# A change to a kernel

A Trainium2 kernel in raw Bass. Each change is traced through the code before it is run; then its result is given, and at the end why.

## The inputs

From the reference program:

~~~python
kernel_name = 'mk_lm_tower_d1_tok_ids768_r4_c03f96'
~~~

The reference program's inputs, by name, type and shape:

~~~text
x: int32 [8, 256]
mask_BS_f1_0: float32 [8, 256]
L0_tok_W3: float32 [64, 5, 3]
L0_tok_W5: float32 [64, 5, 5]
L0_tok_W7: float32 [64, 5, 7]
L0_tok_ln_gamma: float32 [192]
L0_tok_ln_beta: float32 [192]
L0_attn_Wq: float32 [192, 256]
L0_attn_Wk: float32 [192, 256]
L0_attn_Wv: float32 [192, 256]
L0_attn_Wo: float32 [256, 192]
L0_attn_Wg: float32 [192, 192]
L0_ffn_router_w: float32 [192, 8]
L0_ffn_w_gate: float32 [8, 192, 192]
L0_ffn_w_up: float32 [8, 192, 192]
L0_ffn_w_down: float32 [8, 192, 192]
L0_ffn_ws_gate: float32 [192, 768]
L0_ffn_ws_up: float32 [192, 768]
L0_ffn_ws_down: float32 [768, 192]
L0_ffn_sg_w: float32 [192, 1]
L0_ffn_sg_b: float32 [1]
~~~

## The kernel

This version passes the check below. Parts that the changes do not touch are left out, as marked.

~~~python
from contextlib import ExitStack
import concourse.bass as bass
import numpy as np
from concourse import mybir
F32 = mybir.dt.float32
F32R = mybir.dt.float32r
I32 = mybir.dt.int32
U32 = mybir.dt.uint32
ALU = mybir.AluOpType
AX = mybir.AxisListType
ACT = mybir.ActivationFunctionType
AX = mybir.AxisListType
P = 128
B, S, D = 8, 256, 192
TILES = B * S // P
GROUPS = 4
GT = TILES // GROUPS
GN = GT * P
D1 = D - P
HEADS, HD = 4, 64
TAPS, CLS = 7, 5
WIN = TAPS * CLS
EXPERTS, HID = 8, 192
SLOTS = 2 * TILES + EXPERTS - 1
LANES = 3
ROUNDS = SLOTS // LANES
SHARED = 768
HTILES = SHARED // P
CHUNK = 2 * HID
CHUNKS = EXPERTS + 2 * SHARED // CHUNK
ROUTER = 32
WIN_LO = 64
UROWS = WIN_LO + WIN
def pieces(xt, blocks, cols, tok):
    for a, b in ((0, 0), (1, 0), (0, 1), (2, 2), (2, 3)):
        yield xt[:, a, tok], blocks[:, b, cols]
def tower(nc, windows, classes, conv_w, tok_mask, gamma, beta, w_qk, w_vg, w_o, ident_in, w_gu, w_dn, w_sdn,
          w_router, gate_bias, counting, out):
    ctx = ExitStack()
    with ctx:
        def sb(name, shape, dt=F32):
            return ctx.enter_context(nc.sbuf_tensor(name, shape, dt))
        def sem(name):
            return ctx.enter_context(nc.semaphore(name))
        sorted_x = nc.dram_tensor("sorted_x", [SLOTS * P, D], F32, kind="Internal").ap()
        sorted_y = nc.dram_tensor("sorted_y", [SLOTS * P, D], F32, kind="Internal").ap()
        bank = [ctx.enter_context(nc.psum_tensor(f"bank{i}", [P, 512], F32)) for i in range(8)]
        h = sb("h", [P, TILES, D])
        ident = sb("ident", [P, P])
        stat = sb("stat", [P, 3, GT, 6])
        mv = sb("mv", [P, 3, GT, 2])
        var_eps = sb("var_eps", [P, 3, GT])
        rstd = sb("rstd", [P, 2, GT])
        mean3 = sb("mean3", [P, TILES])
        rstd3 = sb("rstd3", [P, TILES])
        half_neg = sb("half_neg", [P, GT])
        zero = sb("zero", [P, D])
        wgu = sb("wgu", [P, 4, CHUNKS * CHUNK], F32R)
        stage = sb("stage", [P, LANES, 2, CHUNK])
        count = sb("count", [P, P + TILES + EXPERTS + SLOTS])
        below, steps = count[:, 0:P], count[:, P:P + TILES]
        desc, slot_no = count[:, P + TILES:P + TILES + EXPERTS], count[:, P + TILES + EXPERTS:]
        ones = sb("ones", [P, P])
        raw_r = sb("raw_r", [P, 2, ROUTER])
        wr = sb("wr", [P, 4, ROUTER], F32R)
        gb = sb("gb", [P, 1])
        half_gb = sb("half_gb", [P, 1])
        early = ExitStack()
        def sa(name, shape, dt=F32):
            return early.enter_context(nc.sbuf_tensor(name, shape, dt))
        xn = sa("xn", [P, GT, D])
        xt = sa("xt", [P, 3, GN], F32R)
# ... lines 73 to 76 left out
        onehot = sa("onehot", [UROWS, GN], F32R)
        cls = sa("cls", [P, 1])
        cw = sa("cw", [UROWS, D])
        cwr = sa("cwr", [UROWS, D], F32R)
        msk = sa("msk", [P, TILES])
        gam = sa("gam", [P, D])
        bet = sa("bet", [P, D])
        emb = sa("emb", [P, GT, D])
        raw_flat = stage[:, :, :, :].rearrange("p a b c -> p (a b c)")
# ... lines 86 to 115 left out
        run = sb("run", [P, 2, EXPERTS + TILES, EXPERTS])
        wide = sb("wide", [P, EXPERTS, TILES])
        ends = sb("ends", [P, 3, 4 + EXPERTS])
        at_slot = sb("at_slot", [1, SLOTS, EXPERTS])
        expert_f = sb("expert_f", [1, SLOTS, 1])
        expert = sb("expert", [1, SLOTS], I32)
        pos_f = sb("pos_f", [P, 2, TILES])
        pos = sb("pos", [P, 2, TILES], I32)
        sg = sb("sg", [P, 2, GN])
        hid = sb("hid", [P, HTILES, GN])
        xs = sb("xs", [P, 2, LANES, D])
        xst = sb("xst", [P, 3, LANES * P], F32R)
        sgs = sb("sgs", [P, LANES, HID])
        hs = sb("hs", [P, LANES, HID])
        hsT = sb("hsT", [P, 2, LANES * P])
        ys = sb("ys", [P, LANES, D])
        back = [x3, wgu[:, 0, 0:TILES * D].bitcast(F32).rearrange("p (t d) -> p t d", d=D)]
        s_win0 = sem("s_win0")
        s_win = sem("s_win")
        s_small = sem("s_small")
        s_aw = sem("s_aw")
        s_idn = sem("s_idn")
        s_const = sem("s_const")
        s_passed = sem("s_passed")
        s_mean = sem("s_mean")
        s_oh = sem("s_oh")
        s_cwr = sem("s_cwr")
        s_whi = sem("s_whi")
        s_wlo = sem("s_wlo")
        s_conv = sem("s_conv")
        s_emb = sem("s_emb")
        s_bn = [sem(f"s_bn{k}") for k in range(3)]
        s_mv = [sem(f"s_mv{k}") for k in range(3)]
        s_ve = [sem(f"s_ve{k}") for k in range(3)]
        s_rs = [sem(f"s_rs{k}") for k in range(3)]
        s_gam = sem("s_gam")
        s_h0 = sem("s_h0")
        s_xn = sem("s_xn")
        s_T = sem("s_T")
        s_hi = sem("s_hi")
        s_lo = sem("s_lo")
        s_proj = sem("s_proj")
        s_act = sem("s_act")
# ... lines 159 to 212 left out
        s_ys = sem("s_ys")
        s_st = [sem(f"s_st{j}") for j in range(LANES)]
        s_back = [sem(f"s_back{t}") for t in range(TILES)]
        s_sum = sem("s_sum")
        s_out = sem("s_out")
        def wait(eng, s, value):
            if not isinstance(value, int) or value > 0:
                eng.wait_ge(s, value)
        def wait_apart(eng, s, value):
            eng.wait_ge(s, value)
            eng.sem_inc(s_passed, 1)
        def down_bank(j):
            return bank[4][:, 0:D] if j == 2 else bank[7][:, j * D:(j + 1) * D]
        def gate_of(g, t):
            return gt[:, bass.ds(g % 2, 1), t, :]
        def tile_of(x, g, t):
            return x[:, bass.ds(g * GT + t, 1)]
        block = ctx.enter_context(nc.Block())
        @block.sync
        def _(sp):
            sp.dma_start(ids[:, 0, :], windows[:, 0:GN]).then_inc(s_win0, 16)
            sp.dma_start(cls[:, :], classes).then_inc(s_small, 16)
            sp.dma_start(msk[:, :], tok_mask).then_inc(s_small, 16)
            sp.dma_start(raw_qk, w_qk).then_inc(s_aw, 16)
            sp.dma_start(raw_vg, w_vg).then_inc(s_aw, 16)
            sp.dma_start(wo[:, :, :], w_o).then_inc(s_idn, 16)
            sp.dma_start(ids[:, 1, :], windows[:, GN:2 * GN]).then_inc(s_win, 16)
            sp.dma_start(count[:, :], counting).then_inc(s_cst, 16)
            sp.dma_start(raw_r[:, :, :], w_router).then_inc(s_cst, 16)
            sp.dma_start(gb[:, :], gate_bias).then_inc(s_cst, 16)
            sp.wait_ge(s_const, 1)
            sp.dma_start(sorted_x.rearrange("(s p) d -> p s d", p=P),
                         zero[:, :].unsqueeze(1).to_broadcast([P, SLOTS, D])).then_inc(s_zx, 16)
            sp.wait_ge(s_wlo, 2)
            for g in range(GROUPS):
                if g in (1, 2):
                    sp.wait_ge(s_oh, g)
                    sp.wait_ge(s_win, 16 * g)
                    sp.dma_start(ids[:, (g + 1) % 2, :], windows[:, (g + 1) * GN:(g + 2) * GN]).then_inc(s_win, 16)
                for j in range(LANES):
                    if g:
                        sp.wait_ge(s_glo, LANES * (g - 1) + j + 1)
                    sp.dma_start(stage[:, j, :, :], w_gu[:, LANES * g + j, :, :]).then_inc(s_wst[j], 16)
            sp.wait_ge(s_res, TILES)
            sp.dma_start(wsdn[:, :, :], w_sdn).then_inc(s_wdn, 16)
            sp.dma_start(wdn[:, :, :, :], w_dn).then_inc(s_wdn, 16)
            def load(i, odd):
                for j in range(LANES):
                    sp.dma_start(xs[:, odd, j, :], sorted_x[bass.ds((i * LANES + j) * P, P), :]
                                 ).then_inc(s_xl[odd * LANES + j], 16)
            def store(i):
                for j in range(LANES):
                    sp.wait_ge(s_ys, LANES * i + j + 1)
                    sp.dma_start(sorted_y[bass.ds((i * LANES + j) * P, P), :], ys[:, j, :]).then_inc(s_st[j], 16)
            sp.wait_ge(s_scat, 16 * 2 * TILES)
            load(0, 0)
            load(1, 1)
            sp.wait_ge(s_xT, 1)
            load(2, 0)
            with sp.Fori(0, (ROUNDS - 3) // 2) as n:
                for k in range(2):
                    sp.wait_ge(s_xT, 2 * n + k + 2)
                    load(2 * n + k + 3, 1 - k)
                    store(2 * n + k)
            for i in range(ROUNDS - 3, ROUNDS):
                store(i)
            for t in range(TILES):
                sp.wait_ge(s_sum, 2 * t + 2)
                sp.wait_ge(s_shr, t + 1)
                sp.dma_start(out[:, t * D:(t + 1) * D], h[:, t, :]).then_inc(s_out, 16)
            sp.wait_ge(s_out, 16 * TILES)
        @block.gpsimd
        def _(pool):
            pool.memset(zero[:, :], 0.0).then_inc(s_const, 1)
            pool.memset(half_neg[:, :], -0.5).then_inc(s_const, 1)
            pool.memset(qz[:, :, :], 0.0).then_inc(s_const, 1)
            def rsqrt(k, g):
                pool.wait_ge(s_ve[k], g + 1)
                out = rstd[:, k, :] if k < 2 else rstd3[:, bass.ds(g * GT, GT)]
                pool.tensor_tensor(out, var_eps[:, k, :], half_neg[:, :], ALU.pow).then_inc(s_rs[k], 1)
            def affine(g, n):
                wait_apart(pool, s_ev, 8 * g + n + 1)
                diag = sT[:, n % 4, :].rearrange("p (b q) -> p b q", q=P)[:, 0::2, :]
                pool.affine_select(out=diag, in_=diag, compare_op=ALU.is_ge, fill=0.0, base=0,
                                   pattern=[[0, 2], [1, P]], channel_multiplier=-1).then_inc(s_mask, 1)
            def low_chunk(g, j):
                pool.wait_ge(s_ghi, LANES * g + j + 1)
                at = bass.ds((LANES * g + j) * CHUNK, CHUNK)
                pool.tensor_tensor(wgu[:, 1::2, at], stage[:, j, :, :], wgu[:, 0::2, at].bitcast(F32),
                                   ALU.subtract).then_inc(s_glo, 1)
            def attention(g, before, more):
                if before:
                    for j in range(LANES):
                        low_chunk(g - 1, j)
                if more:
                    rsqrt(0, g + 1)
                for n in range(8):
                    affine(g, n)
                    if n == 3 and more:
                        rsqrt(1, g + 1)
                    if n == 5 and before:
                        rsqrt(2, g - 1)
            pool.wait_ge(s_const, 2)
            rsqrt(0, 0)
            pool.memset(vp[:, :, :, :], 1.0).then_inc(s_const, 1)
            pool.memset(ones[:, :], 1.0).then_inc(s_const, 1)
            pool.wait_ge(s_whi, 2)
            pool.tensor_tensor(wvg[:, 1::2, :], raw_vg, wvg[:, 0::2, :].bitcast(F32), ALU.subtract).then_inc(s_wlo, 1)
            rsqrt(1, 0)
            attention(0, False, True)
            with pool.Fori(1, GROUPS - 1) as g:
                attention(g, True, True)
            attention(GROUPS - 1, True, False)
            rsqrt(2, GROUPS - 1)
            for j in range(LANES):
                low_chunk(GROUPS - 1, j)
            pool.wait_ge(s_zx, 16)
            pool.wait_ge(s_pos, 1)
            for t in range(TILES):
                for k in range(2):
                    pool.indirect_dma_start(out=sorted_x, out_offset=bass.IndirectOffsetOnAxis(
                        ap=pos[:, k, t:t + 1].bitcast(U32), axis=0), in_=x3[:, t, :], in_offset=None,
                        bounds_check=SLOTS * P - 1, oob_is_err=True).then_inc(s_scat, 16)
            for j in range(LANES):
                pool.wait_ge(s_st[j], 16 * ROUNDS)
            for t in range(TILES):
                for k in range(2):
                    pool.indirect_dma_start(out=back[k][:, t, :], out_offset=None, in_=sorted_y,
                                            in_offset=bass.IndirectOffsetOnAxis(
                        ap=pos[:, k, t:t + 1].bitcast(U32), axis=0),
                        bounds_check=SLOTS * P - 1, oob_is_err=True).then_inc(s_back[t], 16)
        @block.scalar
        def _(act):
            act.dma_start(cw[:, :], conv_w).then_inc(s_small, 16)
            act.dma_start(gam[:, :], gamma).then_inc(s_small, 16)
            act.dma_start(bet[:, :], beta).then_inc(s_small, 16)
            act.dma_start(ident[:, :], ident_in).then_inc(s_idn, 16)
            def embed(g):
                for t in range(GT):
                    if t % 2 == 0:
                        act.wait_ge(s_conv, 2 * g + t // 2 + 1)
                    act.activation(emb[:, t, :], bank[t // 2][:, (t % 2) * D:(t % 2 + 1) * D], ACT.Copy,
                                   scale=msk[:, bass.ds(g * GT + t, 1)]).then_inc(s_emb, 1)
            def high(g):
                act.wait_ge(s_T, g + 1)
                act.activation(xt[:, 0, :], bank[0][:, :], ACT.Copy).then_inc(s_hi, 1)
                act.activation(xt[0:D1, 2, :], bank[1][0:D1, :], ACT.Copy).then_inc(s_hi, 1)
            def feature_parts(g):
                for m in range(4):
                    act.wait_ge(s_proj, 8 * g + m + 1)
                    wait(act, s_phi, 6 * g + (-2, 0, 1, 3)[m])
                    act.activation(xp1[:, m % 2, :], bank[2 + m % 2][:, :], ACT.Copy, bias=1.0).then_inc(s_act, 1)
                    act.activation(ex[:, m % 2, :], bank[2 + m % 2][:, :], ACT.Exp).then_inc(s_act, 1)
            def values_gates(g):
                for t in range(GT):
                    act.wait_ge(s_proj, 8 * g + 5 + t)
                    b = bank[2 + t % 2]
                    v = vp[:, t, :, :].rearrange("p (a b) c -> p a (b c)", b=2)
                    for odd in range(2):
                        act.activation(v[:, :, 3 * HD * odd:3 * HD * odd + HD],
                                       b[:, 0:256].rearrange("p (a b c) -> p a b c", a=2, b=2)[:, :, odd, :],
                                       ACT.Copy).then_inc(s_vg, 1)
                    act.activation(gate_of(g, t)[:, 0, :], b[:, 256:448], ACT.Tanh, scale=0.5).then_inc(s_vg, 1)
            def heads(g, more):
                for n in range(8):
                    act.wait_ge(s_sc, 8 * g + n + 1)
                    if n >= 4:
                        act.wait_ge(s_pv, 8 * g + n - 3)
                    act.activation(sT[:, n % 4, :], bank[4 + n % 2][:, 0:384], ACT.Copy).then_inc(s_ev, 1)
                    if n >= 3 and n % 2:
                        numerators(g, n // 2 - 1)
                    if n == 6 and more:
                        high(g + 1)
                    if n in (1, 3, 5):
                        high_chunk(g, n // 2)
                numerators(g, 3)
            def numerators(g, hd):
                act.wait_ge(s_pv, 8 * g + 2 * hd + 2)
                act.activation(numden[:, hd, :], bank[6 + hd % 2][:, :], ACT.Copy).then_inc(s_nd, 1)
            def high_chunk(g, j):
                act.wait_ge(s_wst[j], 16 * g + 16)
                act.activation(wgu[:, 0::2, bass.ds((LANES * g + j) * CHUNK, CHUNK)], stage[:, j, :, :],
                               ACT.Copy).then_inc(s_ghi, 1)
            def attention(g, more):
                feature_parts(g)
                if more:
                    embed(g + 1)
                values_gates(g)
                heads(g, more)
            act.wait_ge(s_small, 80)
            embed(0)
            act.wait_ge(s_aw, 32)
            act.activation(wqk[:, 0::2, :], raw_qk[:, :, :], ACT.Copy).then_inc(s_whi, 1)
            act.activation(wvg[:, 0::2, :], raw_vg[:, :, :], ACT.Copy).then_inc(s_whi, 1)
            high(0)
            act.wait_ge(s_const, 5)
            attention(0, True)
            with act.Fori(1, GROUPS - 1) as g:
                attention(g, True)
            attention(GROUPS - 1, False)
            act.wait_ge(s_cst, 48)
            act.activation(wr[:, 0::2, :], raw_r[:, :, :], ACT.Copy).then_inc(s_wr, 1)
            act.activation(half_gb[:, :], gb[:, :], ACT.Copy, scale=0.5).then_inc(s_wr, 1)
            def high3(g):
                act.wait_ge(s_T3, g + 1)
                tok = slice(g * GN, (g + 1) * GN)
                act.activation(x3t[:, 0, tok], bank[0][:, :], ACT.Copy).then_inc(s_hi3, 1)
                act.activation(x3t[0:D1, 2, tok], bank[1][0:D1, :], ACT.Copy).then_inc(s_hi3, 1)
            def logits(g):
                act.wait_ge(s_lgT, g + 1)
                if g >= 2:
                    act.wait_ge(s_lg, g - 1)
                act.activation(lgT[:, g % 2, :], bank[2 + g % 2][0:ROUTER, :], ACT.Copy).then_inc(s_lgc, 1)
# ... lines 426 to 431 left out
            act.wait_ge(s_diff, 1)
            act.activation(prob[:, :, :], tmp[:, :, :], ACT.Exp).then_inc(s_exp, 1)
            act.activation(one[:, :, 0], lg[:, :, EXPERTS], ACT.Tanh, bias=half_gb[:, 0:1], scale=0.5).then_inc(s_exp, 1)
            def shared(g, first, behind):
                for m in range(first, behind):
                    act.wait_ge(s_sgu, HTILES * g + m + 1)
                    wait(act, s_hid, HTILES * g + m - 1)
                    act.activation(sg[:, m % 2, :], bank[2 + 2 * (m % 2)][:, :], ACT.Silu).then_inc(s_sg, 1)
# ... lines 440 to 442 left out
            def high_rows(i):
                act.wait_ge(s_xT, i + 1)
                act.activation(xst[:, 0, :], bank[0][:, 0:LANES * P], ACT.Copy).then_inc(s_xhi, 1)
                act.activation(xst[0:D1, 2, :], bank[1][0:D1, 0:LANES * P], ACT.Copy).then_inc(s_xhi, 1)
            def gate(i, j):
                act.wait_ge(s_gu, LANES * i + j + 1)
                act.activation(sgs[:, j, :], bank[2 + j][:, 0:HID], ACT.Silu).then_inc(s_si, 1)
            def results(i):
                for j in range(LANES):
                    act.wait_ge(s_dn, LANES * i + (2, 2, 3)[j])
                    if not isinstance(i, int) or i:
                        act.wait_ge(s_st[j], 16 * i)
                    act.activation(ys[:, j, :], down_bank(j), ACT.Copy).then_inc(s_ys, 1)
            def round_(i, before, more):
                gate(i, 0)
                gate(i, 1)
                gate(i, 2)
                if more:
                    high_rows(i + 1)
                if before:
                    results(i - 1)
                act.wait_ge(s_hT, i + 1)
                act.activation(hsT[:, 0, :], bank[5][:, 0:LANES * P], ACT.Copy).then_inc(s_hTc, 1)
                act.activation(hsT[0:HID - P, 1, :], bank[6][0:HID - P, 0:LANES * P], ACT.Copy).then_inc(s_hTc, 1)
            high_rows(0)
            round_(0, False, True)
            with act.Fori(1, ROUNDS - 1) as i:
                round_(i, True, True)
            round_(ROUNDS - 1, True, False)
            results(ROUNDS - 1)
            shared(2, 2, HTILES)
            shared(3, 0, HTILES)
        @block.vector
        def _(dve):
            def make_onehot(g):
                dve.tensor_scalar(onehot[:, :], ids[:, bass.ds(g % 2, 1), :].rearrange("p a n -> p (a n)"), cls[0:UROWS, 0:1], None,
                                  ALU.is_equal).then_inc(s_oh, 1)
            def statistics(k, g, src, eps):
                for t in range(GT):
                    dve.bn_stats(stat[:, k, t, :], src(t)).then_inc(s_bn[k], 1)
                wait_apart(dve, s_bn[k], g * GT + GT)
                for t in range(GT):
                    dve.bn_aggr(mv[:, k, t, :], stat[:, k, t, :]).then_inc(s_mv[k], 1)
                dve.wait_ge(s_mv[k], g * GT + GT)
                dve.tensor_scalar(var_eps[:, k, :], mv[:, k, :, 1], eps, None, ALU.add).then_inc(s_ve[k], 1)
                if k == 2:
                    dve.tensor_copy(mean3[:, bass.ds(g * GT, GT)], mv[:, k, :, 0]).then_inc(s_mean, 1)
            def embedding_norm(g, n):
                dve.wait_ge(s_rs[0], g + 1)
                for t in range(GT):
                    dve.scalar_tensor_tensor(out=emb[:, t, :], in0=emb[:, t, :], scalar=mv[:, 0, t, 0:1],
                                             in1=gam[:, :], op0=ALU.subtract, op1=ALU.mult).then_inc(s_gam, 1)
                for t in range(GT):
                    dve.wait_ge(s_gam, GT * g + t + 1)
                    dve.scalar_tensor_tensor(out=tile_of(h, g, t)[:, 0, :], in0=emb[:, t, :],
                                             scalar=rstd[:, 0, t:t + 1],
                                             in1=bet[:, :], op0=ALU.mult, op1=ALU.add).then_inc(s_h0, 1)
                wait_apart(dve, s_h0, GT * g + GT)
            def normed(g):
                dve.wait_ge(s_rs[1], g + 1)
                for t in range(GT):
                    dve.tensor_scalar(xn[:, t, :], tile_of(h, g, t)[:, 0, :], mv[:, 1, t, 0:1], rstd[:, 1, t:t + 1],
                                      ALU.subtract, ALU.mult).then_inc(s_xn, 1)
            def low(g):
                dve.wait_ge(s_hi, 2 * g + 2)
                dve.tensor_tensor(xt[:, 1, :], bank[0][:, :], xt[:, 0, :].bitcast(F32), ALU.subtract).then_inc(s_lo, 1)
                dve.tensor_tensor(xt[D1:P, 2, :], bank[1][0:D1, :], xt[0:D1, 2, :].bitcast(F32),
                                  ALU.subtract).then_inc(s_lo, 1)
            def features(g, pair):
                for m in (2 * pair, 2 * pair + 1):
                    dve.wait_ge(s_act, 8 * g + 2 * m + 2)
                    parts = [(kphi[:, pair, :], slice(0, P))] if m % 2 == 0 else \
                        [(qz[0:HD, 2 * pair, :], slice(0, HD)), (qz[HD:P, 2 * pair + 1, :], slice(HD, P))]
                    for dst, r in parts:
                        dve.scalar_tensor_tensor(out=dst, in0=ex[r, m % 2, :], scalar=1.0, in1=xp1[r, m % 2, :],
                                                 op0=ALU.min, op1=ALU.max).then_inc(s_phi, 1)
            def reciprocals(g):
                dve.wait_ge(s_denT, g + 1)
                for odd in range(2):
                    dve.tensor_scalar(den[:, :, odd::2, 0],
                                      bank[4 + odd][:, 384:384 + 2 * GT].rearrange("p (t c) -> p t c", t=GT),
                                      1e-6, None, ALU.max).then_inc(s_den, 1)
                dve.wait_ge(s_den, 2 * g + 2)
                dve.reciprocal(rec[:, :, :, 0], den[:, :, :, 0]).then_inc(s_rec, 1)
                dve.wait_ge(s_rec, g + 1)
                dve.tensor_copy(recB[:, :, :, :], rec[:, :, :, :].to_broadcast([P, GT, HEADS, HD])).then_inc(s_recB, 1)
            def divide(g):
                for hd in range(HEADS):
                    if hd % 2 == 0:
                        dve.wait_ge(s_recT, 2 * g + hd // 2 + 1)
                    r = slice(0, HD) if hd % 2 == 0 else slice(HD, P)
                    dve.tensor_tensor(oT[r, hd // 2, :], bank[4 + hd // 2][r, :], numden[r, hd, :],
                                      ALU.mult).then_inc(s_nrm, 1)
            def residual(g):
                for t in range(GT):
# ... lines 538 to 540 left out
                    dve.scalar_tensor_tensor(out=gg, in0=gg, scalar=1.0,
                                             in1=b[:, (t % 2) * D:(t % 2 + 1) * D], op0=ALU.add,
                                             op1=ALU.mult).then_inc(s_wog, 1)
                for t in range(GT):
                    hh = tile_of(h, g, t)
                    dve.wait_ge(s_wog, 4 * g + t + 1)
                    dve.scalar_tensor_tensor(out=hh, in0=gate_of(g, t), scalar=0.5, in1=hh, op0=ALU.mult,
                                             op1=ALU.add).then_inc(s_res, 1)
            def attention(g, before, more):
                if more:
                    dve.wait_ge(s_win, 16 * g + 16)
                    make_onehot(g + 1)
                features(g, 0)
                if before:
                    reciprocals(g - 1)
                features(g, 1)
                if before:
                    divide(g - 1)
                if more:
                    wait_apart(dve, s_emb, GT * (g + 2))
                    statistics(0, g + 1, lambda t: emb[:, t, :], 1e-12)
                if before:
                    residual(g - 1)
                if more:
                    embedding_norm(g + 1, 0)
                    statistics(1, g + 1, lambda t: tile_of(h, g + 1, t)[:, 0, :], 1e-5)
                if before:
                    wait_apart(dve, s_res, GT * g)
                    statistics(2, g - 1, lambda t: tile_of(h, g - 1, t)[:, 0, :], 1e-5)
                if more:
                    normed(g + 1)
                    low(g + 1)
            dve.wait_ge(s_win0, 16)
            dve.wait_ge(s_small, 80)
            make_onehot(0)
            dve.tensor_copy(cwr[:, :], cw[:, :]).then_inc(s_cwr, 1)
            dve.wait_ge(s_cwr, 1)
            dve.tensor_tensor(cwr[WIN_LO:UROWS, :], cw[WIN_LO:UROWS, :], cwr[WIN_LO:UROWS, :].bitcast(F32),
                              ALU.subtract).then_inc(s_cwr, 1)
            dve.wait_ge(s_emb, GT)
            statistics(0, 0, lambda t: emb[:, t, :], 1e-12)
            embedding_norm(0, 0)
            statistics(1, 0, lambda t: tile_of(h, 0, t)[:, 0, :], 1e-5)
            dve.wait_ge(s_whi, 1)
            dve.tensor_tensor(wqk[:, 1::2, :], raw_qk[:, :, :], wqk[:, 0::2, :].bitcast(F32),
                              ALU.subtract).then_inc(s_wlo, 1)
            normed(0)
            low(0)
            dve.wait_ge(s_const, 5)
            attention(0, False, True)
            with dve.Fori(1, GROUPS - 1) as g:
                attention(g, True, True)
            attention(GROUPS - 1, True, False)
            reciprocals(GROUPS - 1)
            divide(GROUPS - 1)
            residual(GROUPS - 1)
            dve.wait_ge(s_res, GT * GROUPS)
            statistics(2, GROUPS - 1, lambda t: tile_of(h, GROUPS - 1, t)[:, 0, :], 1e-5)
            def normed3(g):
                dve.wait_ge(s_mean, g + 1)
                dve.wait_ge(s_rs[2], g + 1)
                for t in range(GT * g, GT * g + GT):
                    dve.tensor_scalar(x3[:, t, :], h[:, t, :], mean3[:, t:t + 1], rstd3[:, t:t + 1], ALU.subtract,
                                      ALU.mult).then_inc(s_x3, 1)
            def low3(g):
                dve.wait_ge(s_hi3, 2 * g + 2)
                tok = slice(g * GN, (g + 1) * GN)
                dve.tensor_tensor(x3t[:, 1, tok], bank[0][:, :], x3t[:, 0, tok].bitcast(F32),
                                  ALU.subtract).then_inc(s_lo3, 1)
                dve.tensor_tensor(x3t[D1:P, 2, tok], bank[1][0:D1, :], x3t[0:D1, 2, tok].bitcast(F32),
                                  ALU.subtract).then_inc(s_lo3, 1)
            def logits(g):
                dve.wait_ge(s_lg, g + 1)
                dve.tensor_copy(lg[:, g * GT:(g + 1) * GT, :],
                                bank[4][:, 0:GT * ROUTER].rearrange("p (t c) -> p t c", t=GT)[:, :, 0:EXPERTS + 1]
                                ).then_inc(s_lgv, 1)
# ... lines 617 to 626 left out
            def step(ins):
                chain[0] += 1
                ins.then_inc(s_r, 1)
                dve.wait_ge(s_r, chain[0])
            def shared_hidden(g, m):
                dve.wait_ge(s_sg, HTILES * g + m + 1)
                dve.tensor_tensor(hid[:, m, :], bank[3 + 2 * (m % 2)][:, :], sg[:, m % 2, :],
                                  ALU.mult).then_inc(s_hid, 1)
            all3 = [P, TILES, EXPERTS]
            def choose(k):
                step(dve.tensor_reduce(best[:, k, :, 0], prob[:, :, :], AX.X, ALU.max))
                step(dve.tensor_tensor(tmp[:, :, :], prob[:, :, :], best[:, k, :, :].to_broadcast(all3), ALU.is_equal))
                step(dve.tensor_tensor(tmp[:, :, :], tmp[:, :, :], desc.unsqueeze(1).to_broadcast(all3), ALU.mult))
                step(dve.tensor_reduce(tmp2[:, :, 0], tmp[:, :, :], AX.X, ALU.max))
                step(dve.tensor_tensor(pick[:, k, :, :], tmp[:, :, :], tmp2[:, :, 0:1].to_broadcast(all3), ALU.is_equal))
# ... lines 642 to 647 left out
            dve.wait_ge(s_exp, 2)
            step(dve.tensor_reduce(best[:, 0, :, 0], prob[:, :, :], AX.X, ALU.add))
            step(dve.reciprocal(best[:, 1, :, 0], best[:, 0, :, 0]))
            step(dve.tensor_tensor(prob[:, :, :], prob[:, :, :], best[:, 1, :, :].to_broadcast(all3), ALU.mult))
            choose(0)
            step(dve.scalar_tensor_tensor(out=prob[:, :, :], in0=pick[:, 0, :, :], scalar=-2.0, in1=prob[:, :, :],
                                          op0=ALU.mult, op1=ALU.add))
            choose(1)
            dve.tensor_tensor(taken[:, :, :], pick[:, 0, :, :], pick[:, 1, :, :], ALU.add).then_inc(s_taken, 1)
            step(dve.tensor_scalar(alpha[:, 0, :], one[:, :, 0], 0.5, 0.5, ALU.mult, ALU.add))
            step(dve.tensor_scalar(alpha[:, 1, :], alpha[:, 0, :], -1.0, 1.0, ALU.mult, ALU.add))
            step(dve.tensor_tensor(tmp2[:, :, 1], best[:, 0, :, 0], best[:, 1, :, 0], ALU.add))
            step(dve.reciprocal(tmp2[:, :, 2], tmp2[:, :, 1]))
            step(dve.tensor_tensor(tmp2[:, :, 3], tmp2[:, :, 2], alpha[:, 1, :], ALU.mult))
# ... lines 662 to 667 left out
            for n, d in enumerate((1, 2, 4, 8)):
                a, b = n % 2, 1 - n % 2
                step(dve.tensor_tensor(run[:, b, EXPERTS:, :], run[:, a, EXPERTS:, :],
                                       run[:, a, EXPERTS - d:EXPERTS - d + TILES, :], ALU.add))
            total = run[:, 0, EXPERTS + TILES - 1, :]
            shared_hidden(0, 2)
            wide3 = [P, EXPERTS, TILES]
            step(dve.tensor_tensor(wide[:, :, :], total.unsqueeze(2).to_broadcast(wide3),
                                   steps.unsqueeze(1).to_broadcast(wide3), ALU.is_gt))
            step(dve.tensor_reduce(ends[:, 0, 4:], wide[:, :, :], AX.X, ALU.add))
            for n, d in enumerate((1, 2, 4)):
                a, b = n % 2, 1 - n % 2
                step(dve.tensor_tensor(ends[:, b, 4:], ends[:, a, 4:], ends[:, a, 4 - d:4 - d + EXPERTS], ALU.add))
            shared_hidden(0, 3)
            step(dve.scalar_tensor_tensor(out=tmp[:, :, :], in0=ends[:, 1, 3:3 + EXPERTS].unsqueeze(1).to_broadcast(all3),
                                          scalar=float(P), in1=run[:, 0, EXPERTS - 1:EXPERTS - 1 + TILES, :],
                                          op0=ALU.mult, op1=ALU.add))
            step(dve.tensor_tensor(tmp[:, :, :], bank[0][:, 0:P].rearrange("p (t e) -> p t e", t=TILES), tmp[:, :, :],
                                   ALU.add))
            for k in range(2):
                step(dve.tensor_tensor(tmp2[:, :, :], tmp[:, :, :], pick[:, k, :, :], ALU.mult))
                step(dve.tensor_reduce(pos_f[:, k, :], tmp2[:, :, :], AX.X, ALU.add))
            dve.tensor_copy(pos[:, :, :], pos_f[:, :, :]).then_inc(s_pos, 1)
            shared_hidden(0, 4)
            slot3 = [1, SLOTS, EXPERTS]
            step(dve.tensor_tensor(at_slot[:, :, :], slot_no[0:1, :].unsqueeze(2).to_broadcast(slot3),
                                   ends[0:1, 1, 4:].unsqueeze(1).to_broadcast(slot3), ALU.is_ge))
            step(dve.tensor_reduce(expert_f[:, :, 0], at_slot[:, :, :], AX.X, ALU.add))
            dve.tensor_scalar(expert[:, :], expert_f[:, :, 0], float(EXPERTS - 1), None, ALU.min).then_inc(s_eid, 1)
            shared_hidden(0, 5)
            def add_shared(g):
                for t in range(GT):
                    if t % 2 == 0:
                        dve.wait_ge(s_sdn, 2 * g + t // 2 + 1)
                    n = GT * g + t
                    dve.scalar_tensor_tensor(out=h[:, n, :], in0=bank[6 + t // 2][:, (t % 2) * D:(t % 2 + 1) * D],
                                             scalar=alpha[:, 0, n:n + 1], in1=h[:, n, :], op0=ALU.mult,
                                             op1=ALU.add).then_inc(s_shr, 1)
            add_shared(0)
            for m in range(HTILES):
# ... lines 708 to 711 left out
            def low_rows(i):
                dve.wait_ge(s_xhi, 2 * i + 2)
                dve.tensor_tensor(xst[:, 1, :], bank[0][:, 0:LANES * P], xst[:, 0, :].bitcast(F32),
                                  ALU.subtract).then_inc(s_xlo, 1)
                dve.tensor_tensor(xst[D1:P, 2, :], bank[1][0:D1, 0:LANES * P], xst[0:D1, 2, :].bitcast(F32),
                                  ALU.subtract).then_inc(s_xlo, 1)
            def round_(i, more):
                for j in range(LANES):
                    dve.wait_ge(s_si, LANES * i + j + 1)
                    dve.tensor_tensor(hs[:, j, :], bank[2 + j][:, HID:2 * HID], sgs[:, j, :],
                                      ALU.mult).then_inc(s_hs, 1)
                if more:
                    low_rows(i + 1)
            low_rows(0)
# ... lines 726 to 728 left out
            def add_routed(t):
                dve.wait_ge(s_back[t], 32)
                for k in range(2):
                    if k:
                        dve.wait_ge(s_sum, 2 * t + 1)
                    dve.scalar_tensor_tensor(out=h[:, t, :], in0=back[k][:, t, :], scalar=gates[:, k, t:t + 1],
                                             in1=h[:, t, :], op0=ALU.mult, op1=ALU.add).then_inc(s_sum, 1)
            added = 0
            for g, m, upto in [(2, 2, 0), (2, 3, 0), (2, 4, 1), (2, 5, 4)] + \
# ... lines 738 to 747 left out
        def _(pe):
            def embed(g):
                pe.wait_ge(s_oh, g + 1)
                wait(pe, s_lo, 2 * g)
                for t in range(GT):
                    mm = pe.matmul(bank[t // 2][:, (t % 2) * D:(t % 2 + 1) * D], onehot[:, t * P:(t + 1) * P],
                                   cwr[:, :], start=True, stop=True)
                    if t % 2:
                        mm.then_inc(s_conv, 1)
            def transposes(g):
                pe.wait_ge(s_xn, GT * g + GT)
                for t in range(GT):
                    pe.transpose(bank[0][:, t * P:(t + 1) * P], xn[:, t, 0:P], ident[:, :])
                for t in range(GT):
                    mm = pe.transpose(bank[1][0:D1, t * P:(t + 1) * P], xn[:, t, P:D], ident[:, :])
                mm.then_inc(s_T, 1)
            def scores(g, n):
                hd, b = n // 2, n % 2
                if n >= 2:
                    pe.wait_ge(s_ev, 8 * g + n - 1)
                if n % 4 == 0:
                    pe.wait_ge(s_phi, 6 * g + (3 if n == 0 else 6))
                for kt in range(2):
                    o = b * S + kt * P
                    mm = pe.matmul(bank[4 + n % 2][:, kt * S:kt * S + S - kt * P], kphi[:, hd // 2, o:o + P],
                                   qz[:, hd, o:b * S + S], start=True, stop=True)
                mm.then_inc(s_sc, 1)
            def weighted(g, n):
                hd, b = n // 2, n % 2
                if b == 0:
                    wait(pe, s_nd, 4 * g + hd - 1)
                pe.wait_ge(s_mask, 8 * g + n + 1)
                for kt in range(2):
                    mm = pe.matmul(bank[6 + hd % 2][:, b * S + kt * P:b * S + S], vp[:, 2 * b + kt, hd, :],
                                   sT[:, n % 4, kt * S:kt * S + S - kt * P], start=kt == 0, stop=kt == 1)
                mm.then_inc(s_pv, 1)
            def denominators(g):
                for hd in range(HEADS):
                    wait_apart(pe, s_nd, 4 * g + hd + 1)
                    r = HD if hd % 2 == 0 else 0
                    for t in range(GT):
                        c = 384 + 2 * t + hd // 2
                        mm = pe.transpose(bank[4 + hd % 2][:, c:c + 1], numden[r:r + 1, hd, t * P:(t + 1) * P],
                                          ident[r:r + 1, r:r + 1])
                mm.then_inc(s_denT, 1)
            def spread(g):
                pe.wait_ge(s_recB, g + 1)
                for pair in range(2):
                    for t in range(GT):
                        mm = pe.transpose(bank[4 + pair][:, t * P:(t + 1) * P],
                                          recB[:, t, 2 * pair:2 * pair + 2, :].rearrange("p h c -> p (h c)"), ident[:, :])
                    mm.then_inc(s_recT, 1)
            def keys_queries(g, pair):
                if pair == 0:
                    pe.wait_ge(s_lo, 2 * g + 2)
                for m in (2 * pair, 2 * pair + 1):
                    if m < 2:
                        wait(pe, s_vg, 12 * g - 3 + 3 * m)
                    else:
                        pe.wait_ge(s_act, 8 * g + 2 * m - 2)
                    for k, (x, w) in enumerate(pieces(xt, wqk, slice(m * P, (m + 1) * P), slice(0, GN))):
                        mm = pe.matmul(bank[2 + m % 2][:, :], w, x, start=k == 0, stop=k == 4)
                    mm.then_inc(s_proj, 1)
            def values_gates(g):
                for t in range(GT):
                    if t < 2:
                        pe.wait_ge(s_act, 8 * g + 6 + 2 * t)
                    else:
                        pe.wait_ge(s_vg, 12 * g + 3 * t - 3)
                    for k, (x, w) in enumerate(pieces(xt, wvg, slice(0, 448), slice(t * P, (t + 1) * P))):
                        mm = pe.matmul(bank[2 + t % 2][:, 0:448], x, w, start=k == 0, stop=k == 4)
                    mm.then_inc(s_proj, 1)
            def output(g, last):
                pe.wait_ge(s_nrm, 4 * g + 4)
                for t in range(GT):
                    if t % 2 == 0 and not last:
                        pe.wait_ge(s_vg, 12 * (g + 1) + (9, 12)[t // 2])
                    for k in range(2):
                        mm = pe.matmul(bank[2 + t // 2][:, (t % 2) * D:(t % 2 + 1) * D], oT[:, k, t * P:(t + 1) * P],
                                       wo[:, k, :], start=k == 0, stop=k == 1)
                    if t % 2:
                        mm.then_inc(s_wo, 1)
            def attention(g, before, more):
                keys_queries(g, 0)
                if before:
                    denominators(g - 1)
                keys_queries(g, 1)
                if more:
                    embed(g + 1)
                if before:
                    spread(g - 1)
                values_gates(g)
                if before:
                    output(g - 1, False)
                for n in range(8):
                    scores(g, n)
                    if n == 6 and more:
                        transposes(g + 1)
                    if n >= 2:
# ... lines 847 to 855 left out
            pe.wait_ge(s_wlo, 2)
            pe.wait_ge(s_const, 5)
            attention(0, False, True)
            with pe.Fori(1, GROUPS - 1) as g:
# ... lines 860 to 864 left out
            def transposes3(g):
                pe.wait_ge(s_x3, GT * g + GT)
                wait(pe, s_lo3, 2 * g)
                for t in range(GT):
                    pe.transpose(bank[0][:, t * P:(t + 1) * P], x3[:, g * GT + t, 0:P], ident[:, :])
                for t in range(GT):
                    mm = pe.transpose(bank[1][0:D1, t * P:(t + 1) * P], x3[:, g * GT + t, P:D], ident[:, :])
                mm.then_inc(s_T3, 1)
            def router(g):
                pe.wait_ge(s_lo3, 2 * g + 2)
                if g >= 2:
                    pe.wait_ge(s_lgc, g - 1)
                for k, (x, w) in enumerate(pieces(x3t, wr, slice(0, ROUTER), slice(g * GN, (g + 1) * GN))):
                    mm = pe.matmul(bank[2 + g % 2][0:ROUTER, :], w, x, start=k == 0, stop=k == 4)
                mm.then_inc(s_lgT, 1)
            def logits(g):
                pe.wait_ge(s_lgc, g + 1)
                wait(pe, s_lgv, g)
                for t in range(GT):
                    mm = pe.transpose(bank[4][:, t * ROUTER:(t + 1) * ROUTER], lgT[:, g % 2, t * P:(t + 1) * P],
                                      ident[0:ROUTER, 0:ROUTER])
                mm.then_inc(s_lg, 1)
# ... lines 887 to 895 left out
            def counts():
                pe.wait_ge(s_taken, 1)
                m = taken[:, :, :].rearrange("p t e -> p (t e)")
                pe.matmul(bank[0][:, 0:P], below, m, start=True, stop=True)
                pe.matmul(bank[0][:, P:2 * P], ones[:, :], m, start=True, stop=True).then_inc(s_cnt, 1)
            def shared_up(g, m):
                if not isinstance(g, int) or g or m >= 2:
                    pe.wait_ge(s_hid, HTILES * g + m - 1)
                for k in range(2):
                    c = EXPERTS * CHUNK + k * SHARED + m * P
                    for n, (x, w) in enumerate(pieces(x3t, wgu, slice(c, c + P), bass.ds(g * GN, GN))):
                        mm = pe.matmul(bank[2 + 2 * (m % 2) + k][:, :], w, x, start=n == 0, stop=n == 4)
                mm.then_inc(s_sgu, 1)
            def shared_down(g):
                pe.wait_ge(s_hid, HTILES * g + HTILES)
                wait(pe, s_shr, GT * g)
                for t in range(GT):
                    for m in range(HTILES):
                        mm = pe.matmul(bank[6 + t // 2][:, (t % 2) * D:(t % 2 + 1) * D], hid[:, m, t * P:(t + 1) * P],
                                       wsdn[:, m, :], start=m == 0, stop=m == HTILES - 1)
                    if t % 2:
                        mm.then_inc(s_sdn, 1)
# ... lines 918 to 930 left out
            def rows(i, odd, pair):
                for j in range(LANES):
                    pe.wait_ge(s_xl[odd * LANES + j], 16 * pair + 16)
                for j in range(LANES):
                    pe.transpose(bank[0][:, j * P:(j + 1) * P], xs[:, odd, j, 0:P], ident[:, :])
                for j in range(LANES):
                    mm = pe.transpose(bank[1][0:D1, j * P:(j + 1) * P], xs[:, odd, j, P:D], ident[:, :])
                mm.then_inc(s_xT, 1)
            def expert_of(i, j):
                return pe.value_load(expert[0:1, bass.ds(LANES * i + j, 1)], min_val=0, max_val=EXPERTS - 1)
            def up(i, j):
                e = expert_of(i, j)
                if j == 0:
                    pe.wait_ge(s_xlo, 2 * i + 2)
                if not isinstance(i, int) or i:
                    if j == 2:
                        pe.wait_ge(s_ys, LANES * (i - 1))
                for n, (x, w) in enumerate(pieces(xst, wgu, bass.ds(e * CHUNK, CHUNK), slice(j * P, (j + 1) * P))):
                    mm = pe.matmul(bank[2 + j][:, 0:CHUNK], x, w, start=n == 0, stop=n == 4)
                mm.then_inc(s_gu, 1)
            def turn(i):
                for j in range(LANES):
                    pe.wait_ge(s_hs, LANES * i + j + 1)
                    pe.transpose(bank[5][:, j * P:(j + 1) * P], hs[:, j, 0:P], ident[:, :])
                    mm = pe.transpose(bank[6][0:HID - P, j * P:(j + 1) * P], hs[:, j, P:HID], ident[:, :])
                mm.then_inc(s_hT, 1)
            def down(i, more):
                for j in range(LANES):
                    e = expert_of(i, j)
                    if j == 0:
                        pe.wait_ge(s_hTc, 2 * i + 2)
                    if j == 2 and more:
                        pe.wait_ge(s_hs, LANES * (i + 1) + 3)
                    for k, r in ((0, P), (1, HID - P)):
                        mm = pe.matmul(down_bank(j), hsT[0:r, k, j * P:(j + 1) * P],
                                       wdn[0:r, bass.ds(e, 1), k, :].rearrange("p a d -> p (a d)"), start=k == 0, stop=k == 1)
                    mm.then_inc(s_dn, 1)
            def round_(i, before, more, odd, pair):
                up(i, 0)
                up(i, 1)
                if more:
                    rows(i + 1, odd, pair)
                up(i, 2)
                if before:
                    down(i - 1, True)
                turn(i)
# ... lines 977 to 986 left out
            for g in (2, 3):
                for m in range(2 if g == 2 else 0, HTILES):
                    if (g, m) == (2, 3):
                        pe.wait_ge(s_ys, SLOTS)
                    shared_up(g, m)
                shared_down(g)
def lay_out(x, mask, W3, W5, W7, gamma, beta, Wq, Wk, Wv, Wo, Wg, router_w, w_gate, w_up, w_down, ws_gate,
# ... lines 994 to 999 left out
    for n, w in enumerate((W3, W5, W7)):
        k = w.shape[2]
        conv[half - k // 2:half + k // 2 + 1, :, 64 * n:64 * n + 64] = w.transpose(2, 1, 0)
    classes = np.zeros((P, 1), np.float32)
    for lo in (0, WIN_LO):
        classes[lo:lo + WIN, 0] = np.tile(np.arange(CLS), TAPS)
    def doubled(w, pad):
        return np.concatenate([w, np.full((WIN_LO - WIN, w.shape[1]), pad, w.dtype), w])
    def twice(w):
        return np.ascontiguousarray(np.stack([w[:P], np.concatenate([w[P:], w[P:]])], axis=1))
# ... lines 1010 to 1022 left out
    return {
        "windows": doubled(windows, -1), "classes": classes, "conv_w": doubled(conv.reshape(WIN, D), 0),
        "tok_mask": np.ascontiguousarray(mask.reshape(TILES, P).T),
        "gamma": np.ascontiguousarray(np.broadcast_to(gamma, (P, D))),
        "beta": np.ascontiguousarray(np.broadcast_to(beta, (P, D))),
        "w_qk": twice(qk), "w_vg": twice(vg),
        "w_o": np.ascontiguousarray(Wo.reshape(2, P, D).transpose(1, 0, 2)),
# ... lines 1030 to 1035 left out
_ORDER = ["x", "mask_BS_f1_0", "L0_tok_W3", "L0_tok_W5", "L0_tok_W7", "L0_tok_ln_gamma", "L0_tok_ln_beta",
# ... lines 1037 to 1039 left out
def kernel(**inputs):
# ... lines 1041 to 1044 left out
    args = [nc.dram_tensor(f"{name}_dram", a.shape, mybir.dt.from_np(a.dtype), kind="ExternalInput").ap()
            for name, a in arrays.items()]
    out = nc.dram_tensor("out_dram", (P, TILES * D), F32, kind="ExternalOutput").ap()
# ... lines 1048 to 1052 left out
~~~

## The check

Each version is built for the chip and then run in the instruction-level simulator with its race detector on. The run must end, and the outputs must be finite and agree with the reference within bounds. A version can fail by a data race, a semaphore race, a deadlock, NaN or inf, wrong values, a read of memory that it has not written, or a refusal by the build. The simulator fills memory that was never written with NaN and refuses most reads of bytes that still belong to an earlier tile.

## Change 1, to the kernel above

~~~diff
--- before.py
+++ after.py
@@ -32,7 +32,7 @@
 WIN_LO = 64
 UROWS = WIN_LO + WIN
 def pieces(xt, blocks, cols, tok):
-    for a, b in ((0, 0), (1, 0), (0, 1), (2, 2), (2, 3)):
+    for a, b in ((0, 0), (0, 1), (1, 0), (2, 2), (2, 3)):
         yield xt[:, a, tok], blocks[:, b, cols]
 def tower(nc, windows, classes, conv_w, tok_mask, gamma, beta, w_qk, w_vg, w_o, ident_in, w_gu, w_dn, w_sdn,
           w_router, gate_bias, counting, out):
@@ -133,6 +133,8 @@
         s_win0 = sem("s_win0")
         s_win = sem("s_win")
         s_small = sem("s_small")
+        s_msk = sem("s_msk")
+        s_gb = sem("s_gb")
         s_aw = sem("s_aw")
         s_idn = sem("s_idn")
         s_const = sem("s_const")
@@ -230,9 +232,8 @@
         block = ctx.enter_context(nc.Block())
         @block.sync
         def _(sp):
+            sp.dma_start(cls[:, :], classes).then_inc(s_small, 16)
             sp.dma_start(ids[:, 0, :], windows[:, 0:GN]).then_inc(s_win0, 16)
-            sp.dma_start(cls[:, :], classes).then_inc(s_small, 16)
-            sp.dma_start(msk[:, :], tok_mask).then_inc(s_small, 16)
             sp.dma_start(raw_qk, w_qk).then_inc(s_aw, 16)
             sp.dma_start(raw_vg, w_vg).then_inc(s_aw, 16)
             sp.dma_start(wo[:, :, :], w_o).then_inc(s_idn, 16)
@@ -310,8 +311,8 @@
                     affine(g, n)
                     if n == 3 and more:
                         rsqrt(1, g + 1)
-                    if n == 5 and before:
-                        rsqrt(2, g - 1)
+                if before:
+                    rsqrt(2, g - 1)
             pool.wait_ge(s_const, 2)
             rsqrt(0, 0)
             pool.memset(vp[:, :, :, :], 1.0).then_inc(s_const, 1)
@@ -344,8 +345,9 @@
         @block.scalar
         def _(act):
             act.dma_start(cw[:, :], conv_w).then_inc(s_small, 16)
-            act.dma_start(gam[:, :], gamma).then_inc(s_small, 16)
-            act.dma_start(bet[:, :], beta).then_inc(s_small, 16)
+            act.dma_start(msk[:, :], tok_mask).then_inc(s_msk, 16)
+            act.dma_start(gam[:, :], gamma).then_inc(s_gb, 16)
+            act.dma_start(bet[:, :], beta).then_inc(s_gb, 16)
             act.dma_start(ident[:, :], ident_in).then_inc(s_idn, 16)
             def embed(g):
                 for t in range(GT):
@@ -399,7 +401,9 @@
                     embed(g + 1)
                 values_gates(g)
                 heads(g, more)
-            act.wait_ge(s_small, 80)
+            act.wait_ge(s_const, 1)
+            act.activation(rstd3[:, 0:1], zero[:, 0:1], ACT.Exp)
+            act.wait_ge(s_msk, 16)
             embed(0)
             act.wait_ge(s_aw, 32)
             act.activation(wqk[:, 0::2, :], raw_qk[:, :, :], ACT.Copy).then_inc(s_whi, 1)
@@ -564,14 +568,13 @@
                 if more:
                     embedding_norm(g + 1, 0)
                     statistics(1, g + 1, lambda t: tile_of(h, g + 1, t)[:, 0, :], 1e-5)
+                    normed(g + 1)
+                    low(g + 1)
                 if before:
                     wait_apart(dve, s_res, GT * g)
                     statistics(2, g - 1, lambda t: tile_of(h, g - 1, t)[:, 0, :], 1e-5)
-                if more:
-                    normed(g + 1)
-                    low(g + 1)
             dve.wait_ge(s_win0, 16)
-            dve.wait_ge(s_small, 80)
+            dve.wait_ge(s_small, 32)
             make_onehot(0)
             dve.tensor_copy(cwr[:, :], cw[:, :]).then_inc(s_cwr, 1)
             dve.wait_ge(s_cwr, 1)
@@ -579,6 +582,7 @@
                               ALU.subtract).then_inc(s_cwr, 1)
             dve.wait_ge(s_emb, GT)
             statistics(0, 0, lambda t: emb[:, t, :], 1e-12)
+            dve.wait_ge(s_gb, 32)
             embedding_norm(0, 0)
             statistics(1, 0, lambda t: tile_of(h, 0, t)[:, 0, :], 1e-5)
             dve.wait_ge(s_whi, 1)
@@ -799,13 +803,15 @@
                     mm.then_inc(s_recT, 1)
             def keys_queries(g, pair):
                 if pair == 0:
-                    pe.wait_ge(s_lo, 2 * g + 2)
+                    pe.wait_ge(s_hi, 2 * g + 1)
                 for m in (2 * pair, 2 * pair + 1):
                     if m < 2:
                         wait(pe, s_vg, 12 * g - 3 + 3 * m)
                     else:
                         pe.wait_ge(s_act, 8 * g + 2 * m - 2)
                     for k, (x, w) in enumerate(pieces(xt, wqk, slice(m * P, (m + 1) * P), slice(0, GN))):
+                        if m == 0 and k in (2, 3):
+                            pe.wait_ge(s_lo, 2 * g + k - 1)
                         mm = pe.matmul(bank[2 + m % 2][:, :], w, x, start=k == 0, stop=k == 4)
                     mm.then_inc(s_proj, 1)
             def values_gates(g):
~~~

### Trace

1. Hunks in order.
- `pieces`: order is now (0,0), (0,1), (1,0), (2,2), (2,3).
- New semaphores `s_msk` and `s_gb`.
- sync: `cls` goes before `ids`, and the `msk` load leaves.
- gpsimd `attention`: `rsqrt(2, g - 1)` moves from after `affine(g, 5)` to after `affine(g, 7)`.
- scalar DMAs: `msk` on `s_msk`; `gam` and `bet` on `s_gb`.
- scalar start: wait `s_const` 1, an Exp into `rstd3[:, 0:1]`, wait `s_msk` 16.
- vector `attention`: `normed(g+1)` and `low(g+1)` now precede `statistics(2, g-1)`.
- vector start: `s_small` 32, and `s_gb` 32 before `embedding_norm(0, 0)`.
- PE `keys_queries`: waits `s_hi` 2g+1, then at m=0 `s_lo` 2g+1 before k=2 and 2g+2 before k=3.

2. Does each piece find its operand? k=0 and k=1 read `xt[:, 0]`, written by the first increment of `high(g)`, so `s_hi` 2g+1 covers it. k=2 reads `xt[:, 1]`, covered by `s_lo` 2g+1. k=3 and k=4 read `xt[:, 2]`, whose lower part comes from the second `high` and whose upper part from the second `low`. `low` waits `s_hi` 2g+2, so `s_lo` 2g+2 covers both. Weights: `pe.wait_ge(s_wlo, 2)` stands before `attention(0...)`. The start flag stays on k=0 and stop on k=4. `router` and `up` wait for all low parts at the front, so the new order is harmless there.

3. Does the earlier PE start overwrite bank 2 while vector reads it? At g=2, banks 2 and 3 last held `output(0)`, read by `residual(0)` in vector `attention(1)`. `normed(2)` follows that on vector, then `s_xn` 12, `transposes(2)`, `s_T` 3, `high(2)`, `s_hi` 5. The wait on `s_hi` carries the order. The scalar reads of `values_gates(1)` are closed by `s_vg` 21 and 24.

4. Initial loads. `s_small` now gets 16 from `cls` and 16 from `cw`, total 32, equal to the vector wait. `gam` and `bet` give `s_gb` 32, waited for before `embedding_norm`, their first reader. `msk` gives `s_msk` 16 before `embed(0)`. Every wait takes a full total, so partial DMA counts cannot pass it.

5. Exp into `rstd3[:, 0:1]`: source `zero` is written by the first gpsimd memset, which gives `s_const` 1. Both operands are SBUF fp32, with equal shape [128, 1]. The next writer of that column is `rsqrt(2, 0)`, reached through `embed(0)`, `s_emb`, vector statistics and `s_ve[2]`; the scalar queue is strict FIFO. Exp(0) is finite and is overwritten before `normed3` reads it.

6. Can vector block in `low(g+1)` while gpsimd waits for `s_ve[2]`? Take g=1. `low(2)` needs `s_hi` 6, from scalar at n=6, which needs `s_T` 3, `s_sc` 15 and `s_pv` 11 and 12. These need `affine(1, 0..3)`. `rsqrt(1, 2)`, after `affine(1, 3)`, waits `s_ve[1]` 3, from `statistics(1, 2)`, still ahead of `low(2)`. `high_chunk(1, j)` needs stage loads, which need `low_chunk(0, j)` at the start of gpsimd `attention(1)`. The moved `rsqrt(2, 0)` blocks no affine of its own iteration. No cycle.

7. `xn` and `xt` reuse: `normed(g+1)` follows `low(g)`, which waited for `s_hi`, set after `transposes(g)` completed. `low(g+1)` waits for `high(g+1)`, behind PE `transposes(g+1)`, issued after the PE reads of group g. Order holds.

8. The moved `rsqrt(2, g-1)` reads `var_eps[:, 2, :]`, a single buffer for all groups. Vector rewrites it in the next `statistics(2, ...)`: `dve.tensor_scalar(var_eps[:, k, :], ...)`. Vector never waits on `s_rs[2]` there. Which line orders the rewrite after the read? Middle trip: `rsqrt(2, 0)` at the end of gpsimd `attention(1)`, rewrite by `statistics(2, 1)` in vector `attention(2)`. Gpsimd next runs `low_chunk(1, j)` and `rsqrt(0, 3)`; vector's `embedding_norm(3, 0)` waits `s_rs[0]` 4 before `statistics(2, 1)`. Ordered by the chain through the following gpsimd instruction.

9. Last trip: the read is `rsqrt(2, 1)` at the end of gpsimd `attention(2)`, the rewrite is `statistics(2, 2)` in vector `attention(3)`, where `more` is False. No `embedding_norm` runs, so no `s_rs` wait stands before it. Chain of vector waits:
- `features(3)`: `s_act`, from scalar `feature_parts(3)`, from PE `keys_queries(3)`.
- `reciprocals(2)`: `s_denT` 3, from `s_nd` 12, from `s_pv` 24, from `s_mask` 24, which is `affine(2, 7)`.
- `divide(2)`: `s_recT`, from PE `spread(2)`, from vector's own `s_recB`.
- `residual(2)`: its opening lines are left out; the matching PE `output(2)` waits `s_nrm` and `s_vg`.

The latest gpsimd instruction reached is `affine(2, 7)`. Before the change `rsqrt(2, 1)` stood ahead of `affine(2, 6)`, so `s_mask` covered it. Now it stands after `affine(2, 7)` and is not covered.

10. Could another gpsimd signal reach vector? After `rsqrt(2, 1)` come `low_chunk(2, j)`, giving `s_glo` 7 to 9. Sync then loads stage for group 3, and scalar waits `s_wst[j]` 64 in `high_chunk(3, j)`, inside `heads(3)`. Scalar work that vector needs here, `feature_parts(3)` and `values_gates(3)`, precedes `heads(3)`. So that path does not help.

11. The same holds once more. `rsqrt(2, 2)` now follows `affine(3, 7)`. Vector's `statistics(2, 3)` rewrites `var_eps[:, 2, :]` after `reciprocals(3)`, `divide(3)` and `residual(3)`, whose chain ends at `s_mask` 32, which is `affine(3, 7)`. After `rsqrt(2, 2)` gpsimd next issues `rsqrt(2, 3)`, which itself waits for the rewrite. No printed increment after the read returns to vector before the write.

12. Does timing hide it? The read normally runs soon after the last affine, with vector far behind, so values would likely stay right. A detector based on ordering still sees a gpsimd read and a vector write of the same bytes with nothing between. The Trainium skill's architecture overview says engines run in parallel and synchronize only through semaphores.

13. Weighing: operands, counts and deadlock close. The open fault is the unordered reuse of `var_eps[:, 2, :]`, first at `rsqrt(2, 1)` against `statistics(2, 2)`, then at `rsqrt(2, 2)` against `statistics(2, 3)`. The remaining doubt is the omitted lines of `residual` and how strictly the detector judges a write after a read that is far apart in time. A data race is the forecast.

Verdict before the run: it fails with a data race (chance of passing: 24 in 100).

### Result

The version failed with a data race.

~~~text
RaceCondition: Single-core race (core 0)
WRITE(var_eps) without proper synchronization with prior op READ(var_eps) which is Pool instruction #51, but this WRITE is only synchronized with Pool instructions through #50.
Prior Instruction I-457 :  PL TensorTensor out=[dt.float32@rstd3_set:R[Pool_tmp_462][[16, 128], [1, 4]]] in=[dt.float32@var_eps_set+8:[[12, 128], [1, 4]], dt.float32@half_neg_set:[[4, 128], [1, 4]]] op=AluOpType.pow  update:S[s_rs2]++1
Current Instruction I-1675 : DVE TensorScalarPtr wait:S[s_mv2]>=12 out=[dt.float32@var_eps_set+8:[[12, 128], [1, 4]]] in=[dt.float32@mv_set+17:[[24, 128], [2, 4]], 0.00001] op0=AluOpType.add reverse0=False op1=AluOpType.bypass reverse1=False apply_transpose=False is_tensor_scalar_addr=False is_scalar_tensor_tensor=False is_tensor_tensor_scan=False negate_second_output=False  update:S[s_ve2]++1
~~~

## Trying a fix

Step 9 found it: Pool #51 (I-457, `s_rs2`) is `rsqrt(2, 1)`; I-1675, waiting `s_mv2` 12, is `statistics(2, 2)`. Step 11's next pair needs the same order. A vector wait on `s_rs[2]` supplies both while keeping the moved `rsqrt`.

~~~diff
--- before.py
+++ after.py
@@ -488,4 +488,6 @@
                 for t in range(GT):
                     dve.bn_aggr(mv[:, k, t, :], stat[:, k, t, :]).then_inc(s_mv[k], 1)
+                if k == 2:
+                    wait(dve, s_rs[2], g)
                 dve.wait_ge(s_mv[k], g * GT + GT)
                 dve.tensor_scalar(var_eps[:, k, :], mv[:, k, :, 1], eps, None, ALU.add).then_inc(s_ve[k], 1)
~~~

Before group g is written, `s_rs[2]` at g proves that `rsqrt(2, g - 1)` finished reading. That read needs only earlier vector work, so no cycle appears. The next increment follows through `s_ve[2]`, so the count is safe. In the first loop trip the wait is for zero at run time, as `results(i - 1)` already does. A later fault that the stop at I-1675 hid is the remaining risk; passing is likely. Chance of passing: 86 in 100.

The patched version passed the check.

The run confirms that the added wait closes the reported race, and the check found no further fault; the patched version was not run on a chip. It cures the fault: each rewrite follows the previous group's read. The forecast's "needs only earlier vector work" is too narrow: the read also stands behind `affine(g, 7)`, which waits `s_ev` from scalar.

## Why change 1 failed

A single buffer may be rewritten once the last read of it is covered by something that the writer waits for. That rule comes from the message; the Trainium skill's architecture overview also calls unsynchronized access to one memory a real hazard. Before the change the mask increments after the read covered it. A chip could give group 1 the variances of group 2, though vector has much work in between; not run.

The trace in hindsight. The forecast was right, and by the true cause. Step 9 decided it, by following vector's waits to the last Pool instruction that they reach. It rested partly on the left-out opening of `residual`, step 12 guessed at timing, and step 13 left open how strictly the detector judges. The result settles both doubts: no hidden wait covers the read, and distance in time does not excuse it. Step 11's second place was not reached by the failing run; in the patched version the same wait covers it.

To carry over. When a compute instruction's read of a reused single buffer moves later on its engine, find the last increment on a compute instruction or a drain of that engine that the next writer's waits reach, and check that the read carries that increment or stands before it. Do this for the loop's peeled last trip too, where conditional waits such as `embedding_norm`'s drop out.
